# A change to a kernel

A Trainium2 kernel in raw Bass. Each change is traced through the code before it is run; then its result is given, and at the end why.

## The inputs

From the reference program:

~~~python
kernel_name = 'mk_xattn_ffn_d1_seqx_r2_e8ff2b'
~~~

The reference program's inputs, by name, type and shape:

~~~text
x: float32 [2, 2048, 512]
ctx_768: float32 [2, 77, 384]
L0_xattn_Wq: float32 [512, 1024]
L0_xattn_Wk: float32 [384, 1024]
L0_xattn_Wv: float32 [384, 1024]
L0_xattn_Wout: float32 [1024, 512]
L0_xattn_bout: float32 [512]
L0_ffn_W_r: float32 [512, 512]
L0_ffn_W_k: float32 [512, 512]
L0_ffn_W_v: float32 [512, 512]
L0_ffn_mu_r: float32 [512]
L0_ffn_mu_k: float32 [512]
~~~

## The kernel

This version passes the check below. Parts that the changes do not touch are left out, as marked.

~~~python
from contextlib import ExitStack
import concourse.bass as bass
from concourse import mybir
F32 = mybir.dt.float32
F32R = mybir.dt.float32r
ALU = mybir.AluOpType
ACT = mybir.ActivationFunctionType
X = mybir.AxisListType.X
P = 128
Q = 32
HEADS = 8
STRETCH = 1.5
EPS = 1e-5
BANK = 512
def xattn_ffn(nc, x, ctx_768, Wq, Wk, Wv, Wout, bout, W_r, W_k, W_v, mu_r, mu_k, out):
    batches, seq, D = x.shape
    C = ctx_768.shape[2]
    J = ctx_768.shape[0] * ctx_768.shape[1]
    inner = Wq.shape[1]
    DH = inner // HEADS
    assert DH == P and D == 4 * P and C % P == 0 and P < J < 2 * P
    DC = D // P
    CC = C // P
    TILES = batches * seq // P
    GROUP = 4
    GROUPS = TILES // GROUP
    PAIRS = TILES // 2
    GROUPS_PER_BATCH = seq // P // GROUP
    HPB = BANK // J
    HEAD_BANKS = [(b, min(b + HPB, HEADS)) for b in range(0, HEADS, HPB)]
# ... lines 31 to 36 stand in the diff
    BLOCKS = FULL + 2
    WIDE = BLOCKS * Q
    HIGH1, ONE1 = QK, QK + REST
    HIGH2, ONE2 = ONE1 + 1, ONE1 + 1 + REST
    assert Q < 2 * REST + 1 < 2 * Q and ONE2 < WIDE and FULL == 9
    HIGH_ROWS = ONE1 + 1 - (FULL + 1) * Q
    SPLIT = J // Q
    FIRST = J - SPLIT * Q
    assert 0 < FIRST < Q and Q - REST < REST
    P_GROUPS = [(0, 4), (4, 8), (8, BLOCKS)]
    EARLY = HEAD_BANKS[1][1]
# ... lines 48 to 52 left out
    p_dram = nc.dram_tensor("prob_rows", (TILES * P, 4 * WIDE), F32, kind="Internal").ap()
    x2_dram = nc.dram_tensor("x2_rows", (TILES * P, D), F32, kind="Internal").ap()
    with ExitStack() as stack:
# ... lines 56 to 62 left out
        def sb(name, shape, dt=F32, at=None):
            offset = cursor[0] if at is None else at
            if at is None:
                cursor[0] += size_of(shape)
            assert offset + size_of(shape) <= nc.sbuf_top, (name, offset, size_of(shape), nc.sbuf_top)
            return nc.alloc_sbuf_tensor_at(name, shape, dt, offset=offset)
        A_hi = sb("A_hi", [P, DC, HJ], F32R)
        A_lo = sb("A_lo", [P, DC, HJ], F32R)
# ... lines 71 to 74 left out
        at_ffn_weights = cursor[0]
        WT, turned_w = {}, {}
        for w in ("k", "r", "v"):
            hi, at_low = sb(f"W{w}T_hi", [P, DC, D], F32R), cursor[0]
            WT[w] = (hi, sb(f"W{w}T_lo", [P, DC, D], F32R))
            if w != "v":
                turned_w[w] = sb(f"W{w}T", [P, DC, D], at=at_low)
        x_in = [sb(f"x_in{i}", [P, D]) for i in range(4)]
        normed = sb("normed", [P, D])
# ... lines 84 to 88 left out
        xT_lo = sb("xT_lo", [P, DC, P], F32R, at=at_xT)
        probs = sb("probs", [P, 4, WIDE])
        probs_high = probs[:].bitcast(F32R)
        at_probs_handed = cursor[0]
# ... lines 93 to 97 left out
        pT_lo = sb("pT_lo", [P, FULL, P], F32R, at=at_pT_rows)
# ... lines 99 to 102 left out
        for w in "kr":
            at_mixed = cursor[0]
            mixed[w] = sb(f"x{w}", [P, DC, 2 * P])
            mixed_lo[w] = sb(f"x{w}_lo", [P, DC, 2 * P], F32R, at=at_mixed)
# ... lines 107 to 109 left out
        act_lo = sb("act_lo", [P, DC, 2 * P], F32R, at=at_act)
# ... lines 111 to 113 left out
        delta = [sb(f"delta{i}", [P, DC, P], at=at_gate + i * size_of([P, D])) for i in range(2)]
        at_xn2T = cursor[0]
        xn2T = sb("xn2T", [P, DC, 2 * P + 1])
        identity = sb("identity", [P, P])
# ... lines 118 to 123 left out
        stats1 = sb("stats1", [P, 2])
        var1 = sb("var1", [P, 1])
        rstd1 = sb("rstd1", [P, 1])
        shift1 = sb("shift1", [P, 1])
        raw2 = sb("raw2", [P, 6])
        stats2 = sb("stats2", [P, 2])
        var2 = sb("var2", [P, 1])
        rstd2 = sb("rstd2", [P, 1])
        shift2 = sb("shift2", [P, 1])
# ... lines 133 to 141 stand in the diff
                 "r": sb("raw_wr", [P, 4 * DC, P], at=at_raw + size_of([P, DC, D])),
                 "v": sb("raw_wv", [P, DC, D], at=at_act)}
        at = at_B
        kT = sb("kT", [P, HEADS, J], at=at)
        at += size_of([P, HEADS, J])
        ctx0 = sb("ctx0", [P, C], at=at)
        at += size_of([P, C])
        ctx1 = sb("ctx1", [J - P, C], at=at)
        at += size_of([P, C])
        wk = sb("wk", [P, CC, inner], at=at)
        at += size_of([P, CC, inner])
        wv = sb("wv", [P, CC, inner], at=at)
        assert at + size_of([P, CC, inner]) <= at_ffn_weights
        vT = sb("vT", [P, HEADS, J], at=at_pT)
        picked = sb("picked", [P, 4, 4, Q], at=at_pT_rows)
        bias_rows = sb("bias_rows", [P, D], at=at_pT_rows + size_of([P, 4, 4, Q]))
# ... lines 158 to 164 stand in the diff
        packed_rows = sb("packed_rows", [P, D], at=at_xn2T)
        def bank(name):
            return stack.enter_context(nc.psum_tensor(name, [P, BANK], F32))
        S = [bank(f"scores{i}") for i in range(3)]
        T = [bank(f"ffn{i}") for i in range(3)]
        O = bank("attended")
        XB = bank("spare")
        def sem(name):
            return stack.enter_context(nc.semaphore(name))
        ctx_loaded = sem("ctx_loaded")
        wk_loaded = [sem(f"wk_loaded{i}") for i in range(CC)]
        wq_loaded = [sem(f"wq_loaded{i}") for i in range(2)]
        wv_loaded, wout_loaded, mu_loaded = sem("wv_loaded"), sem("wout_loaded"), sem("mu_loaded")
        ffn_loaded = {w: sem(f"ffn_{w}_loaded") for w in "krv"}
        x_loaded = [sem(f"x_loaded{i}") for i in range(4)]
        stored = [sem(f"stored{i}") for i in range(4)]
        identity_zeroed, identity_ready = sem("identity_zeroed"), sem("identity_ready")
        consts_ready, rows_zeroed, high_marked, rows_marked = (
# ... lines 183 to 191 stand in the diff
            sem("picked_cleared"), sem("picked_ready"), sem("bias_cleared"), sem("bias_loaded"))
        B_done, B_hi_ready, B_ready = sem("B_done"), sem("B_hi_ready"), sem("B_ready")
        packed_rows_ready, packed_hi_ready, packed_lo_ready, packed_part_ready, packed_ready = (
            sem("packed_rows_ready"), sem("packed_hi_ready"), sem("packed_lo_ready"), sem("packed_part_ready"),
            sem("packed_ready"))
        W_turned, W_hi_ready, W_ready = sem("W_turned"), sem("W_hi_ready"), sem("W_ready")
        Wv_turned, Wv_hi_ready, Wv_ready = sem("Wv_turned"), sem("Wv_hi_ready"), sem("Wv_ready")
        raw1_ready, stats1_ready, var1_ready, rstd1_ready, shift1_ready, xn_ready = (
            sem("raw1_ready"), sem("stats1_ready"), sem("var1_ready"), sem("rstd1_ready"), sem("shift1_ready"),
# ... lines 201 to 249 left out
            step(GROUPS, 1)
        def x_view(rows):
            return rows[:].rearrange("p (c k) -> p c k", k=P)
        def in_quarters(rows):
            return rows[:].rearrange("p (c q i) -> p c q i", q=4, i=Q)
        def by_quarter(rows):
            return rows[:].rearrange("p (q c i) -> p c q i", q=4, i=Q)
        def head_columns(h):
# ... lines 258 to 273 stand in the diff
                sp.dma_start(x_in[i][:], xt[i * P:(i + 1) * P, :]).then_inc(x_loaded[i], 16)
            sp.dma_start(ctx0[:], ctx_rows[0:P, :]).then_inc(ctx_loaded, 16)
# ... lines 276 to 283 stand in the diff
            load_rows(wout, Wout, wout_loaded)
            load_x_in(2)
            def load_quarters(w, src):
                rows = src.rearrange("(b i) (q k) -> q i b k", i=Q, q=4)
                for q in range(4):
                    sp.dma_start(raw_w[w][q * Q:(q + 1) * Q, :, :], rows[q]).then_inc(ffn_loaded[w], 16)
            load_quarters("k", W_k)
            load_quarters("r", W_r)
            load_x_in(3)
            def load_bias():
                sp.wait_ge(bias_cleared, 1)
                bias = bout.rearrange("(a d) -> a d", a=1)
                for row in (ONE1 % Q, ONE2 % Q):
                    sp.dma_start(bias_rows[row:row + 1, :], bias).then_inc(bias_loaded, 16)
            def store_x(t):
                sp.wait_ge(xn_ready, t + 1)
                sp.dma_start(x_dram[bass.ds(t * P, P), :], normed[:]).then_inc(xn_stored, 16)
            def hand(dram, t, landed):
                rows = dram[bass.ds(t * P, P), :].rearrange("(r i) (q k) -> q i r k", i=Q, q=4)
                for q in range(4):
                    sp.dma_start(handed[q * Q:(q + 1) * Q, :].rearrange("i (r k) -> i r k", r=4), rows[q]
                                 ).then_inc(landed, 16)
            def hand_x(t):
                sp.wait_ge(xn_stored, 16 * (t - 1))
                if begun(t - 5):
                    sp.wait_ge(xn2T_ready, 2 if isinstance(t, int) and t == 5 else t - 3)
                elif begun(t - 3):
                    sp.wait_ge(x_turned, t)
                hand(x_dram, t, xn_handed)
            def store_probs(t):
                sp.wait_ge(probs_ready, t + 1)
                sp.dma_start(p_dram[bass.ds(t * P, P), :], probs[:].rearrange("p q k -> p (q k)")
                             ).then_inc(probs_stored, 16)
            def hand_probs(t):
                sp.wait_ge(probs_stored, 16 * (t + 1))
                if begun(t - 1):
                    sp.wait_ge(probs_turned, t)
                rows = p_dram[bass.ds(t * P, P), :].rearrange("(r i) (q k) -> q i r k", i=Q, q=4)
                for q in range(4):
                    sp.dma_start(probs_handed[q * Q:(q + 1) * Q, :, :], rows[q]).then_inc(probs_landed, 16)
            def store_x2(t):
                sp.wait_ge(xn2_ready, t + 1)
                sp.dma_start(x2_dram[bass.ds(t * P, P), :], normed2[:]).then_inc(xn2_stored, 16)
            def hand_x2(t):
                sp.wait_ge(xn2_stored, 16 * (t + 1))
                if not begun(t - 2):
                    sp.wait_ge(x_turned, 5)
                    if begun(t - 1):
                        sp.wait_ge(xn2T_ready, t)
                elif is_tile(t + 3):
                    sp.wait_ge(x_turned, t + 4)
                else:
                    sp.wait_ge(xn2T_ready, t)
                hand(x2_dram, t, xn2_handed)
            def load_x(t, slot):
                sp.wait_ge(x2_ready, t - 3)
                sp.dma_start(x_in[slot][:], xt[bass.ds(t * P, P), :]).then_inc(x_loaded[slot], 16)
            def store(q, j, slot):
                sp.wait_ge(out_ready, 2 * q + j + 1)
                sp.dma_start(yt[bass.ds((2 * q + j) * P, P), :], x2[slot][:]).then_inc(stored[slot], 16)
            def store_last():
                rows = yt[(TILES - 1) * P:TILES * P, :]
                for i in range(2):
                    cols = slice(i * D // 2, (i + 1) * D // 2)
                    sp.wait_ge(last_ready, i + 1)
                    sp.dma_start(rows[:, cols], x2[3][:, cols]).then_inc(stored[3], 16)
# ... lines 350 to 371 left out
            sp.dma_start(x_early[0][:], xt[4 * P:5 * P, :]).then_inc(early_loaded[0], 16)
            load_rows(raw_w["v"], W_v, ffn_loaded["v"])
            with nc.allow_non_contiguous_dma(reason="two vectors of 512 as columns"):
                for w, src in (("k", mu_k), ("r", mu_r)):
                    for q in range(4):
                        part = src[q * P:(q + 1) * P].rearrange("(k i) -> i k", i=Q)
                        sp.dma_start(mu[w][q * Q:(q + 1) * Q, :], part).then_inc(mu_loaded, 16)
            sp.dma_start(x_early[1][:], xt[5 * P:6 * P, :]).then_inc(early_loaded[1], 16)
            sp.wait_ge(consts_ready, 1)
# ... lines 381 to 400 left out
            turns(sp, step)
            store(PAIRS - 1, 0, 2)
            store_last()
            for i in range(4):
                sp.wait_ge(stored[i], 16 * (GROUPS + i // 3))
        @block.tensor
        def _(te):
# ... lines 408 to 411 left out
            def turn_x(t):
                te.wait_ge(xn_ready, t + 1)
                if begun(t - 1):
                    te.wait_ge(xT_ready, t)
                rows = normed2 if t else normed
                for c in range(DC):
                    last = te.transpose(O[:, c * P:(c + 1) * P], rows[:, c * P:(c + 1) * P], identity[:])
                last.then_inc(x_turned, 1)
            def scores(t):
                te.wait_ge(xT_ready, t + 1)
                hi, lo = x1T if isinstance(t, int) and t == 1 else (xT_hi, xT_lo)
# ... lines 423 to 429 stand in the diff
                            te.wait_ge(B_ready, FULL)
                        elif b == 1:
                            te.wait_ge(packed_ready, 1)
                        else:
                            te.wait_ge(packed_rows_ready, 1)
                    elif begun(t - 1):
                        te.wait_ge(exp_done, 3 * t + b - 2)
                    n0, n1 = h0 * J, h1 * J
                    for c in range(DC):
                        last = three_passes(banks[b][:, 0:n1 - n0], (hi[:, c, :], lo[:, c, :]),
                                            (A_hi[:, c, n0:n1], A_lo[:, c, n0:n1]), c == 0, c == DC - 1)
                    last.then_inc(scores_done, 1)
            def attend(t):
                if begun(t - 1):
                    te.wait_ge(x2_ready, t)
                for g, (c0, c1) in enumerate(P_GROUPS):
                    te.wait_ge(pT_ready, 3 * t + g + 1)
                    for c in range(c0, min(c1, FULL)):
                        if isinstance(t, int) and t == 0:
                            te.wait_ge(B_ready, c + 1)
                        three_passes(O[:], (pT_hi[:, c, :], pT_lo[:, c, :]), (B_hi[:, c, :], B_lo[:, c, :]),
# ... lines 451 to 453 left out
                te.matmul(O[:], pT_hi[:, FULL, :], B_packed[:, 0, :], start=False, stop=False)
                last = te.matmul(O[:], pT_hi[:, FULL + 1, :], B_packed[:, 1, :], start=False, stop=True)
                last.then_inc(attended, 1)
            def ffn_rows(bank, parts, j, weights, ready=None):
                for c in range(DC):
                    if ready and c % 2 == 0:
                        te.wait_ge(ready[0], ready[1] + c // 2)
                    rows = tuple(p[:, c, j * P:(j + 1) * P] for p in parts)
                    last = three_passes(bank[:], rows, tuple(w[:, c, :] for w in weights), c == 0, c == DC - 1)
                return last
            def gate_rows(q, j):
# ... lines 465 to 470 left out
                ffn_rows(T[0], (mixed_hi["r"], mixed_lo["r"]), j, WT["r"]).then_inc(r_done, 1)
            def key_columns(q):
                te.wait_ge(mixed_split["k"], 2 * q + 2)
                for j in range(2):
                    if begun(q - 1):
                        te.wait_ge(gated, 2 * q + j - 1)
                    for m in (2 * j, 2 * j + 1):
                        for c in range(DC):
                            cols = tuple(w[:, c, m * P:(m + 1) * P] for w in WT["k"])
                            last = three_passes(T[1 + j][:, (m % 2) * 2 * P:(m % 2 + 1) * 2 * P], cols,
# ... lines 481 to 483 left out
            def value_rows(q, j):
                te.wait_ge(square_ready, 2 * q + j + 1)
                ffn_rows(T[1 + j], (act_hi, act_lo), j, WT["v"], (act_split, 2 * q + 1)).then_inc(kv_done, 1)
            def turn_last_x2():
                te.wait_ge(xn2_ready, TILES)
                te.wait_ge(exp_done, 3 * TILES)
                for c in range(DC):
                    last = te.transpose(S[0][:, c * P:(c + 1) * P], normed2[:, c * P:(c + 1) * P], identity[:])
                last.then_inc(last_turned, 1)
            def last_value_rows():
                rows = tuple(a[:, :, P:2 * P] for a in (act_hi, act_lo))
                te.wait_ge(square_ready, 2 * PAIRS)
                for i, bank in enumerate(LAST_BANKS):
                    cols = slice(i * D // 2, (i + 1) * D // 2)
                    for c in range(DC):
                        last = three_passes(bank[:, 0:D // 2], tuple(r[:, c, :] for r in rows),
                                            tuple(w[:, c, cols] for w in WT["v"]), c == 0, c == DC - 1)
                    last.then_inc(last_done, 1)
            def turn_weights(w):
# ... lines 503 to 505 left out
                for c, bank in enumerate(W_BANKS):
                    for m in range(DC):
                        last = te.transpose(bank[:, m * P:(m + 1) * P], raw_w[w][:, m, c * P:(c + 1) * P], identity[:])
# ... lines 509 to 527 left out
            def values_out(c):
# ... lines 529 to 533 left out
                for q in range(4):
                    h = 2 * q if c < SPLIT else 2 * q + 1
                    if c == SPLIT:
                        cols = picked[:, q, 0, :]
                    elif c < FULL:
                        at = c * Q - (h % 2) * J
                        cols = vT[:, h, at:at + Q]
                    else:
                        cols = picked[:, q, 2 + c - FULL, :]
                    rows = bank[q * Q:(q + 1) * Q, :]
                    last = te.matmul(rows, cols, wout[:, 2 * q if c == SPLIT else h, :], start=True, stop=c != SPLIT)
                if c == SPLIT:
                    for q in range(4):
                        last = te.matmul(bank[q * Q:(q + 1) * Q, :], picked[:, q, 1, :], wout[:, 2 * q + 1, :],
                                         start=False, stop=True)
                last.then_inc(B_done, 1)
            def keep_busy(n):
                for _ in range(n):
                    te.matmul(T[0][:, 0:P], normed[:, 0:P], normed[:, 0:P], start=True, stop=True)
            te.wait_ge(busy_ready, 1)
            keep_busy(5)
# ... lines 555 to 613 stand in the diff
            te.wait_ge(vT_ready, 3)
            te.wait_ge(picked_ready, 1)
            for c in range(BLOCKS):
                values_out(c)
            scores(2)
            attend(0)
            turn_weights("v")
            scores(3)
            attend(1)
            turns(te, step)
        @block.scalar
        def _(act_e):
            copy = nc.scalar.copy
            def x_norm(t, slot):
                act_e.wait_ge(shift1_ready, t + 1)
                if begun(t - 3):
                    act_e.wait_ge(xn_stored, 16 * (t - 2))
                elif begun(t - 2):
                    act_e.wait_ge(x_turned, 1)
                to = x_view((normed, normed2)[t]) if turned_by_pe(t) else by_quarter(normed)
                rows = x_in[slot] if slot is not None else x_early[t - 4]
                rows = x_view(rows) if turned_by_pe(t) else in_quarters(rows)
                nc.scalar.activation(to, rows, ACT.Identity, bias=shift1[:], scale=rstd1[:]).then_inc(xn_ready, 1)
            def x2_norm(t, slot):
                act_e.wait_ge(shift2_ready, t + 1)
                if begun(t - 1):
                    act_e.wait_ge(xn2_stored, 16 * t)
                else:
                    act_e.wait_ge(x_turned, 2)
                to = in_quarters(normed2) if is_last(t) else normed2[:]
                rows = by_quarter(x2[slot]) if is_last(t) else x2[slot][:]
                nc.scalar.activation(to, rows, ACT.Identity, bias=shift2[:], scale=rstd2[:]).then_inc(xn2_ready, 1)
            def x_hi(t):
                act_e.wait_ge(x_turned, t + 1)
                if begun(t - 2):
                    act_e.wait_ge(scores_done, 3 * t)
                copy((x1T[0] if isinstance(t, int) and t == 1 else xT_hi)[:], x_view(O) if turned_by_pe(t) else xT[:]).then_inc(xT_hi_ready, 1)
            def exponentials(t, b):
                h0, h1 = HEAD_BANKS[b]
                if b == 0:
                    if begun(t - 1):
                        act_e.wait_ge(probs_stored, 16 * t)
                act_e.wait_ge(max_ready, 3 * t + b + 1)
                for h in range(h0, h1):
                    q, cols = head_columns(h)
                    last = nc.scalar.activation(probs[:, q, cols], score_banks(t)[b][:, (h - h0) * J:(h - h0 + 1) * J],
                                                ACT.Exp, bias=neg_max[:, h:h + 1], accum_out=row_sum[:, h:h + 1])
                last.then_inc(exp_done, 1)
            def normalise_early(t):
                act_e.wait_ge(inv_ready, 2 * t + 1)
                for h in range(EARLY):
                    q, cols = head_columns(h)
                    last = nc.scalar.mul(probs[:, q, cols], probs[:, q, cols], inv_sum[:, h:h + 1])
                last.then_inc(normalised_early, 1)
            def pack_hi(t):
                act_e.wait_ge(normalised_early, t + 1)
                act_e.wait_ge(normalised_late, t + 1)
                rest = probs[:, :, FULL * Q:QK]
                copy(probs_high[:, :, HIGH1:HIGH1 + REST], rest)
                copy(probs_high[:, :, HIGH2:HIGH2 + REST], rest).then_inc(high_ready, 1)
            def probs_hi(t, g):
                c0, c1 = P_GROUPS[g]
                if g == 0:
                    act_e.wait_ge(probs_turned, t + 1)
                    if begun(t - 1):
                        act_e.wait_ge(attended, t)
                copy(pT_hi[:, c0:c1, :], pT[:, c0:c1, :]).then_inc(pT_hi_ready, 1)
            def mixed_high(w, t, half):
                cols = slice(half * P, (half + 1) * P)
                act_e.wait_ge(mixed_ready[w], t + 1)
                copy(mixed_hi[w][:, :, cols], mixed[w][:, :, cols]).then_inc(mixed_hi_ready[w], 1)
            def squares_hi(q):
                if begun(q - 1):
                    act_e.wait_ge(kv_done, 2 * q)
                for j in range(2):
                    act_e.wait_ge(square_ready, 2 * q + j + 1)
                    copy(act_hi[:, 2 * j:2 * j + 2, :], act[:, 2 * j:2 * j + 2, :]).then_inc(act_hi_ready, 1)
            def squares(q, j):
                if j == 0 and begun(q - 1):
                    act_e.wait_ge(kv_done, 2 * q)
                act_e.wait_ge(k_done, 2 * q + j + 1)
                a = act[:, 2 * j:2 * j + 2, :]
                nc.scalar.activation(a, T[1 + j][:].rearrange("p (c k) -> p c k", k=2 * P), ACT.Relu
                                     ).then_inc(relu_ready, 1)
                act_e.wait_ge(relu_ready, 2 * q + j + 1)
                nc.scalar.activation(a, a, ACT.Square).then_inc(square_ready, 1)
            def open_gate(q, half, t):
                act_e.wait_ge(r_done, 2 * q + half + 1)
                if is_tile(t - 1) and not is_last(t - 1):
                    act_e.wait_ge(mixed_ready["r"], t)
                else:
                    act_e.wait_ge(out_ready, 2 * q - 1 + half)
                nc.scalar.activation(gate[half][:], T[0][:], ACT.Tanh, scale=0.5).then_inc(gate_ready, 1)
            def weights_hi(w):
                for c in range(DC):
                    if w == "v":
                        act_e.wait_ge(Wv_turned, c + 1)
                        nc.scalar.mul(WT[w][0][:, c, :], W_BANKS[c][:], 0.5).then_inc(Wv_hi_ready, 1)
                    else:
                        act_e.wait_ge(W_turned, DC * "kr".index(w) + DC)
                        copy(WT[w][0][:, c, :], turned_w[w][:, c, :]).then_inc(W_hi_ready, 1)
            def values_hi(c):
                act_e.wait_ge(B_done, c + 1)
                bank = B_BANKS[c % len(B_BANKS)]
                if c < FULL:
                    copy(B_hi[:, c, :], bank[:]).then_inc(B_hi_ready, 1)
                else:
                    copy(B_packed[:, 0, :], bank[:]).then_inc(packed_ready, 1)
            def packed_values_hi():
                act_e.wait_ge(packed_rows_ready, 1)
                copy(packed_high[:], packed_rows[:]).then_inc(packed_hi_ready, 1)
            def step(g, s):
# ... lines 726 to 742 left out
                if is_pair(q):
                    open_gate(q, half, t)
                if is_tile(t):
                    x2_norm(t, s)
                if is_tile(t + 1):
                    for i in range(3):
                        probs_hi(t + 1, i)
                if is_pair(q) and half == 0:
# ... lines 751 to 770 stand in the diff
                    x_norm(1, 1)
            x_hi(0)
            for b, (h0, h1) in enumerate(HEAD_BANKS):
                act_e.wait_ge(values_done, b + 1)
                copy(vT[:, h0:h1, :], V_BANKS[b][:, 0:(h1 - h0) * J].rearrange("p (h j) -> p h j", j=J)
                     ).then_inc(vT_ready, 1)
            x_norm(2, 2)
            x_hi(1)
# ... lines 779 to 831 left out
            turns(act_e, step, from_second=True)
        @block.vector
        def _(dve):
            v = nc.vector
            def low_part(dst, value, hi):
                return v.tensor_tensor(dst, value, hi.bitcast(F32), ALU.subtract)
            def statistics(rows, raw, stats, raw_ready, stats_ready, t):
                v.bn_stats(raw[:], rows[:]).then_inc(raw_ready, 1)
# ... lines 840 to 842 left out
            def x_statistics(t, slot, loads):
                if slot is None:
                    dve.wait_ge(early_loaded[t - 4], 16)
                else:
                    dve.wait_ge(x_loaded[slot], 16 * loads)
                if begun(t - 1):
                    dve.wait_ge(shift1_ready, t)
                statistics(x_in[slot] if slot is not None else x_early[t - 4], raw1, stats1, raw1_ready, stats1_ready, t)
            def turn_blocks(dst, src, width):
                blocks = "p (r k i) -> p r k i"
                return v.transpose(dst.rearrange("p k (r i) -> p r k i", i=Q),
                                   src.rearrange(blocks, r=4, k=width, i=Q))
# ... lines 855 to 858 left out
            def x_lo(t):
                dve.wait_ge(xT_hi_ready, t + 1)
                hi, lo = x1T if isinstance(t, int) and t == 1 else (xT_hi, xT_lo)
                low_part(lo[:], x_view(O) if turned_by_pe(t) else xT[:], hi[:]).then_inc(xT_ready, 1)
            def x2_turn(t, half, pair):
                if half == 1 and begun(pair - 1):
                    dve.wait_ge(halo_kept, pair)
                if is_last(t):
                    dve.wait_ge(last_turned, 1)
                    v.tensor_copy(xn2T[:, :, 1 + half * P:1 + (half + 1) * P], x_view(S[0])).then_inc(xn2T_ready, 1)
# ... lines 869 to 878 left out
            def probs_lo(t, g):
# ... lines 880 to 882 left out
                low_part(pT_lo[:, c0:c1, :], pT[:, c0:c1, :], pT_hi[:, c0:c1, :]).then_inc(pT_ready, 1)
            def maxima(t, b):
                h0, h1 = HEAD_BANKS[b]
                dve.wait_ge(scores_done, 3 * t + b + 1)
                v.tensor_reduce(neg_max[:, h0:h1], score_banks(t)[b][:, 0:(h1 - h0) * J].rearrange("p (h j) -> p h j", j=J),
                                X, ALU.max, negate=True).then_inc(max_ready, 1)
# ... lines 889 to 893 left out
            def normalise_late(t):
                dve.wait_ge(exp_done, 3 * t + 3)
                v.reciprocal(inv_sum[:, EARLY:HEADS], row_sum[:, EARLY:HEADS]).then_inc(inv_ready, 1)
                dve.wait_ge(inv_ready, 2 * t + 2)
                heads = probs[:, EARLY // 2, 0:QK].rearrange("p (h j) -> p h j", j=J)
                scale = inv_sum[:, EARLY:HEADS].unsqueeze(2).to_broadcast([P, HEADS - EARLY, J])
                v.tensor_tensor(heads, heads, scale, ALU.mult).then_inc(normalised_late, 1)
            def pack_lo(t):
                dve.wait_ge(high_ready, t + 1)
                rest = probs[:, :, FULL * Q:QK]
                low_part(rest, rest, probs_high[:, :, HIGH1:HIGH1 + REST]).then_inc(probs_ready, 1)
            def add_x(t, g, slot):
                dve.wait_ge(attended, t + 1)
                if begun(t - 4):
                    dve.wait_ge(stored[slot], 16 * g)
                v.tensor_tensor(x2[slot][:], O[:], x_in[slot][:], ALU.add).then_inc(x2_ready, 1)
# ... lines 910 to 912 left out
                statistics(x2[slot], raw2, stats2, raw2_ready, stats2_ready, t)
            def mixed_change(t, half):
                return x_view(normed) if is_last(t) else delta[1 - half][:]
            def mix_change(t, half, pair):
                cols, before = slice(1 + half * P, 1 + (half + 1) * P), slice(half * P, (half + 1) * P)
# ... lines 918 to 926 left out
                v.tensor_tensor(mixed_change(t, half), xn2T[:, :, cols], xn2T[:, :, before], ALU.subtract
                                ).then_inc(delta_ready, 1)
            def mix(w, t, half, pair):
                before = slice(half * P, (half + 1) * P)
# ... lines 931 to 937 left out
                for c in range(DC):
                    last = v.scalar_tensor_tensor(out=mixed[w][:, c, before], in0=change[:, c, :],
                                                  scalar=mu[w][:, c:c + 1], in1=xn2T[:, c, before],
                                                  op0=ALU.mult, op1=ALU.add)
                last.then_inc(mixed_ready[w], 1)
            def mixed_low(w, t, half):
                cols = slice(half * P, (half + 1) * P)
                dve.wait_ge(mixed_hi_ready[w], t + 1)
                low_part(mixed_lo[w][:, :, cols], mixed[w][:, :, cols], mixed_hi[w][:, :, cols]
                         ).then_inc(mixed_split[w], 1)
            def squares_lo(q):
                for j in range(2):
                    dve.wait_ge(act_hi_ready, 2 * q + j + 1)
                    low_part(act_lo[:, 2 * j:2 * j + 2, :], act[:, 2 * j:2 * j + 2, :],
                             act_hi[:, 2 * j:2 * j + 2, :]).then_inc(act_split, 1)
            def open_values(q, j):
                dve.wait_ge(gate_ready, 2 * q + j + 1)
                dve.wait_ge(kv_done, 2 * q + j + 1)
                v.scalar_tensor_tensor(out=gate[j][:], in0=gate[j][:], scalar=1.0, in1=T[1 + j][:],
                                       op0=ALU.add, op1=ALU.mult).then_inc(gated, 1)
            def last_rows():
                dve.wait_ge(gate_ready, 2 * PAIRS)
                for i, bank in enumerate(LAST_BANKS):
                    cols = slice(i * D // 2, (i + 1) * D // 2)
                    dve.wait_ge(last_done, i + 1)
                    v.scalar_tensor_tensor(out=gate[1][:, cols], in0=gate[1][:, cols], scalar=1.0,
                                           in1=bank[:, 0:D // 2], op0=ALU.add, op1=ALU.mult).then_inc(last_gated, 1)
                    dve.wait_ge(last_gated, i + 1)
                    v.tensor_tensor(x2[3][:, cols], gate[1][:, cols], x2[3][:, cols], ALU.add).then_inc(last_ready, 1)
            def weights_turn(w, blocks):
                dve.wait_ge(ffn_loaded[w], 64)
                to = turned_w[w][:].rearrange("p k (b r i) -> p b r k i", r=4, i=Q)
                for b in blocks:
                    rows = raw_w[w][:, 4 * b:4 * b + 4, :].rearrange("p r (k i) -> p r k i", i=Q)
                    v.transpose(to[:, b], rows).then_inc(W_turned, 1)
            def weights_lo(w, chunks=range(DC)):
                for c in chunks:
                    hi, lo = WT[w][0][:, c, :], WT[w][1][:, c, :]
                    if w == "v":
                        dve.wait_ge(Wv_hi_ready, c + 1)
                        v.scalar_tensor_tensor(out=lo, in0=W_BANKS[c][:], scalar=0.5, in1=hi.bitcast(F32),
                                               op0=ALU.mult, op1=ALU.subtract).then_inc(Wv_ready, 1)
                    else:
                        dve.wait_ge(W_hi_ready, DC * "kr".index(w) + c + 1)
                        low_part(lo, turned_w[w][:, c, :], hi).then_inc(W_ready, 1)
            def values_lo(c):
                dve.wait_ge(B_hi_ready, c + 1)
                low_part(B_lo[:, c, :], B_BANKS[c % len(B_BANKS)][:], B_hi[:, c, :]).then_inc(B_ready, 1)
            def pack_values():
                dve.wait_ge(bias_loaded, 32)
                dve.wait_ge(B_done, BLOCKS)
                v.tensor_tensor(packed_rows[:], B_BANKS[(FULL + 1) % len(B_BANKS)][:], bias_rows[:], ALU.add
                                ).then_inc(packed_rows_ready, 1)
            def pack_values_lo():
                dve.wait_ge(packed_hi_ready, 1)
                dve.wait_ge(rows_marked, 1)
                low_part(packed_part[:], packed_rows[:], packed_high[:]).then_inc(packed_lo_ready, 1)
                dve.wait_ge(packed_lo_ready, 1)
                v.tensor_scalar(packed_part[:], packed_part[:], low_rows[:], None, ALU.mult).then_inc(packed_part_ready, 1)
                dve.wait_ge(packed_part_ready, 1)
                v.scalar_tensor_tensor(out=B_packed[:, 1, :], in0=packed_high[:].bitcast(F32), scalar=high_rows[:],
                                       in1=packed_part[:], op0=ALU.mult, op1=ALU.add).then_inc(packed_ready, 1)
            def step(g, s):
                t, q, half = place(g, s)
                pair = q if half == 0 else q + 1
                if comes_in_steps(t + 3):
                    x_statistics(t + 3, (s + 3) % 4, g + (s + 3) // 4 + 1)
# ... lines 1005 to 1028 left out
                    x_lo(t + 3)
                if is_tile(t + 2):
                    pack_lo(t + 2)
                if is_tile(t):
                    add_x(t, g, s)
                if is_tile(t + 1):
                    probs_turn(t + 1)
                    for i in range(3):
                        probs_lo(t + 1, i)
# ... lines 1038 to 1061 stand in the diff
            weights_turn("k", range(0, 2))
            maxima(0, 0)
            weights_turn("k", range(2, 4))
            maxima(0, 1)
            x_statistics(3, 3, 1)
            maxima(0, 2)
            weights_turn("r", range(0, 2))
            inverse_early(0)
# ... lines 1070 to 1090 left out
            x_statistics(4, None, 1)
# ... lines 1092 to 1094 left out
            x_statistics(5, None, 1)
# ... lines 1096 to 1146 left out
        def _(pool):
            gp = nc.gpsimd
            def inverse_root(stats, var, rstd, shift, stats_ready, var_ready, rstd_ready, shift_ready, norm_ready, n):
# ... lines 1150 to 1153 left out
                gp.tensor_scalar(var[:], stats[:, 1:2], EPS, 1.0, ALU.add, ALU.mult).then_inc(var_ready, 1)
# ... lines 1155 to 1158 left out
                gp.tensor_scalar(shift[:], stats[:, 0:1], rstd[:], -1.0, ALU.mult, ALU.mult).then_inc(shift_ready, 1)
# ... lines 1160 to 1173 left out
            def output(q, j, slot):
                pool.wait_ge(gated, 2 * q + j + 1)
                gp.tensor_tensor(x2[slot][:], gate[j][:], x2[slot][:], ALU.add).then_inc(out_ready, 1)
            def pick_columns():
# ... lines 1178 to 1180 left out
                rest = quarter[:, :, FULL * Q:QK]
                high1, high2 = HIGH1 - FULL * Q, HIGH2 - (FULL + 1) * Q
                gp.tensor_copy(picked[:, :, 0, 0:FIRST], quarter[:, :, SPLIT * Q:J])
                gp.tensor_copy(picked[:, :, 1, FIRST:Q], quarter[:, :, J:(SPLIT + 1) * Q])
                gp.tensor_copy(picked[:, :, 2, 0:REST], rest)
                gp.tensor_copy(picked[:, :, 2, high1:Q], rest[:, :, 0:Q - high1])
                gp.tensor_copy(picked[:, :, 3, 0:REST - (Q - high1)], rest[:, :, Q - high1:REST])
# ... lines 1188 to 1200 left out
            gp.memset(identity[:], 0.0).then_inc(identity_zeroed, 1)
            pool.wait_ge(identity_zeroed, 1)
            gp.affine_select(out=identity[:], in_=identity[:], compare_op=ALU.not_equal, fill=1.0, base=0,
# ... lines 1204 to 1211 left out
            for q in range(4):
                last = gp.memset(high_rows[q * Q:q * Q + HIGH_ROWS, :], 1.0)
            last.then_inc(high_marked, 1)
            pool.wait_ge(high_marked, 1)
            gp.tensor_scalar(low_rows[:], high_rows[:], -1.0, 1.0, ALU.mult, ALU.add).then_inc(rows_marked, 1)
# ... lines 1217 to 1248 left out
~~~

## The check

Each version is built for the chip and then run in the instruction-level simulator with its race detector on. The run must end, and the outputs must be finite and agree with the reference within bounds. A version can fail by a data race, a semaphore race, a deadlock, NaN or inf, wrong values, a read of memory that it has not written, or a refusal by the build. The simulator fills memory that was never written with NaN and refuses most reads of bytes that still belong to an earlier tile.

## Change 1, to the kernel above

~~~diff
--- before.py
+++ after.py
@@ -31,6 +31,7 @@
     assert len(HEAD_BANKS) == 3 and GROUPS_PER_BATCH == 4
     SCALE = float(DH) ** -0.5
     HJ = HEADS * J
+    KJ = J + 1
     QK = 2 * J
     FULL = QK // Q
     REST = QK - FULL * Q
@@ -133,9 +134,8 @@
         neg_max = sb("neg_max", [P, HEADS])
         row_sum = sb("row_sum", [P, HEADS])
         inv_sum = sb("inv_sum", [P, HEADS])
-        key_sum = sb("key_sum", [P, HEADS])
         key_shift = sb("key_shift", [P, HEADS])
-        wq = sb("wq", [P, DC, inner], at=at_ffn_weights)
+        wq = sb("wq", [P, 4 * DC, inner // 4], at=at_ffn_weights)
         wqT = sb("wqT", [P, HEADS, D], at=at_ffn_weights + size_of([P, DC, inner]))
         at_raw = at_ffn_weights + 2 * size_of([P, DC, inner])
         raw_w = {"k": sb("raw_wk", [P, 4 * DC, P], at=at_raw),
@@ -158,7 +158,7 @@
         x_early = [sb(f"x_early{i}", [P, D], at=at_x2 + (3 - i) * size_of([P, D])) for i in range(2)]
         wout = sb("wout", [P, HEADS, D], at=at_mix)
         assert at_mix + size_of([P, HEADS, D]) <= at_act
-        ctxT = sb("ctxT", [P, CC, J], at=at_probs_handed)
+        ctxT = sb("ctxT", [P, CC, KJ], at=at_probs_handed)
         x1T = (sb("x1T_hi", [P, DC, P], F32R, at=at_gate), sb("x1T_lo", [P, DC, P], F32R, at=at_gate + size_of([P, D])))
         packed_high = sb("packed_high", [P, D], F32R, at=at_gate)
         packed_part = sb("packed_part", [P, D], at=at_gate + size_of([P, D]))
@@ -183,9 +183,8 @@
             sem("consts_ready"), sem("rows_zeroed"), sem("high_marked"), sem("rows_marked"))
         early_loaded = [sem(f"early_loaded{i}") for i in range(2)]
         busy_ready, ctxT_turned, ctxT_ready = sem("busy_ready"), sem("ctxT_turned"), sem("ctxT_ready")
-        keys_done, keys_summed, keys_shifted, kT_ready, wq_turned = (
-            sem("keys_done"), sem("keys_summed"), sem("keys_shifted"), sem("kT_ready"), sem("wq_turned"))
-        wqT_even_ready, wqT_odd_ready = sem("wqT_even_ready"), sem("wqT_odd_ready")
+        keys_done, keys_shifted, kT_ready, wq_turned = (
+            sem("keys_done"), sem("keys_shifted"), sem("kT_ready"), sem("wq_turned"))
         A_done, A_hi_ready, A_ready = sem("A_done"), sem("A_hi_ready"), sem("A_ready")
         values_done, vT_ready = sem("values_done"), sem("vT_ready")
         picked_cleared, picked_ready, bias_cleared, bias_loaded = (
@@ -258,16 +257,15 @@
             return h // 2, slice((h % 2) * J, (h % 2 + 1) * J)
         def score_banks(t):
             return T if isinstance(t, int) and t == 1 else S
-        WQ_BANKS = T + [XB]
-        A_BANKS = [S, T]
-        V_BANKS = [XB, T[0], T[1]]
+        A_BANKS = [[S[0], S[1], O, T[0]], [T[1], T[2], XB, S[2]]]
+        V_BANKS = [T[0], XB, T[1]]
         B_BANKS = [S[0], S[1], S[2], XB]
         LAST_BANKS = [T[2], S[1]]
         W_BANKS = [T[2], XB, T[0], T[1]]
         block = stack.enter_context(nc.Block())
         @block.sync
         def _(sp):
-            wq_rows = Wq.rearrange("(c p) n -> p c n", p=P)
+            wq_rows = Wq.rearrange("(b i) (q n) -> q i b n", i=Q, q=4)
             def load_rows(dst, src, loaded):
                 sp.dma_start(dst[:], src.rearrange("(c p) n -> p c n", p=P)).then_inc(loaded, 16)
             def load_x_in(i):
@@ -276,8 +274,9 @@
             for c in range(CC):
                 sp.dma_start(wk[:, c, :], Wk[c * P:(c + 1) * P, :]).then_inc(wk_loaded[c], 16)
             for i in range(2):
-                cols = slice(4 * i * P, 4 * (i + 1) * P)
-                sp.dma_start(wq[:, :, cols], wq_rows[:, :, cols]).then_inc(wq_loaded[i], 16)
+                half = slice(2 * DC * i, 2 * DC * (i + 1))
+                for q in range(4):
+                    sp.dma_start(wq[q * Q:(q + 1) * Q, half, :], wq_rows[q][:, half, :]).then_inc(wq_loaded[i], 16)
             load_x_in(0)
             load_rows(wv, Wv, wv_loaded)
             load_x_in(1)
@@ -423,7 +422,6 @@
                 banks = score_banks(t)
                 for b, (h0, h1) in enumerate(HEAD_BANKS):
                     if isinstance(t, int) and t == 1:
-                        te.wait_ge(A_ready, 3 * DC)
                         te.wait_ge(vT_ready, 3)
                     elif isinstance(t, int) and t == 2:
                         if b == 0:
@@ -555,59 +553,56 @@
             te.wait_ge(identity_ready, 1)
             te.wait_ge(ctx_loaded, 32)
             for c in range(CC):
-                te.transpose(XB[:, c * J:c * J + P], ctx0[:, c * P:(c + 1) * P], identity[:])
+                te.transpose(XB[:, c * KJ:c * KJ + P], ctx0[:, c * P:(c + 1) * P], identity[:])
             for c in range(CC):
-                last = te.transpose(XB[:, c * J + P:(c + 1) * J], ctx1[:, c * P:(c + 1) * P],
-                                    identity[0:J - P, 0:J - P])
+                te.transpose(XB[:, c * KJ + P:c * KJ + J], ctx1[:, c * P:(c + 1) * P], identity[0:J - P, 0:J - P])
+            for c in range(CC):
+                total = XB[:, c * KJ + J:(c + 1) * KJ]
+                te.matmul(total, ctx0[:, c * P:(c + 1) * P], normed[:, 0:1], start=True, stop=False)
+                last = te.matmul(total, ctx1[:, c * P:(c + 1) * P], normed[0:J - P, 0:1], start=False, stop=True)
             last.then_inc(ctxT_turned, 1)
             keep_busy(2)
             te.wait_ge(ctxT_ready, 1)
             for c in range(CC):
                 te.wait_ge(wk_loaded[c], 16)
-                for b, (h0, h1) in enumerate(HEAD_BANKS):
-                    for h in range(h0, h1):
-                        last = te.matmul(S[b][:, (h - h0) * J:(h - h0 + 1) * J], wk[:, c, h * P:(h + 1) * P],
-                                         ctxT[:, c, :], start=(c == 0 and h == h0), stop=(c == CC - 1 and h == h1 - 1))
+                for b, (s0, s1) in enumerate(HEAD_BANKS):
+                    for slot in range(s0, s1):
+                        for q in range(4):
+                            at = (2 * q + slot // 4) * P + slot % 4 * Q
+                            last = te.matmul(S[b][q * Q:(q + 1) * Q, (slot - s0) * KJ:(slot - s0 + 1) * KJ],
+                                             wk[:, c, at:at + Q], ctxT[:, c, :],
+                                             start=(c == 0 and slot == s0), stop=(c == CC - 1 and slot == s1 - 1))
                     if c == CC - 1:
                         last.then_inc(keys_done, 1)
-            for h in range(HEADS):
-                te.wait_ge(wq_loaded[h // 4], 16)
-                if WQ_BANKS[h % len(WQ_BANKS)] is XB:
+            for c in range(DC):
+                if c == 1:
                     te.wait_ge(ctxT_ready, 1)
-                if h >= len(WQ_BANKS):
-                    n = h - len(WQ_BANKS)
-                    te.wait_ge((wqT_even_ready, wqT_odd_ready)[n % 2], n // 2 + 1)
-                for c in range(DC):
-                    last = te.transpose(WQ_BANKS[h % len(WQ_BANKS)][:, c * P:(c + 1) * P],
-                                        wq[:, c, h * P:(h + 1) * P], identity[:])
-                last.then_inc(wq_turned, 1)
-            for c in range(DC):
                 if c >= 2:
-                    te.wait_ge(A_ready, 3 * (c - 1))
-                for b, (h0, h1) in enumerate(HEAD_BANKS):
-                    if c == 0:
-                        te.wait_ge(kT_ready, b + 1)
-                        te.wait_ge(wqT_even_ready, (h1 + 1) // 2)
-                        te.wait_ge(wqT_odd_ready, h1 // 2)
-                    if c == 1 and b == 0:
-                        te.wait_ge(wqT_even_ready, HEADS // 2)
-                        te.wait_ge(wqT_odd_ready, HEADS // 2)
-                    for h in range(h0, h1):
-                        last = te.matmul(A_BANKS[c % 2][b][:, (h - h0) * J:(h - h0 + 1) * J],
-                                         wqT[:, h, c * P:(c + 1) * P], kT[:, h, :], start=True, stop=True)
-                    last.then_inc(A_done, 1)
+                    te.wait_ge(A_ready, 4 * (c - 1))
+                for e in range(2):
+                    te.wait_ge(wq_turned, 2 * c + e + 1)
+                    for b in range(4):
+                        slot = 4 * e + b
+                        if c == 0:
+                            te.wait_ge(kT_ready, 3 if e or b == 3 else slot // HPB + 1)
+                        for q in range(4):
+                            rows = slice(q * Q, (q + 1) * Q)
+                            last = te.matmul(A_BANKS[c % 2][q][:, e * J:(e + 1) * J],
+                                             wqT[rows, slot, c * P:(c + 1) * P], kT[rows, slot, :],
+                                             start=b == 0, stop=b == 3)
+                last.then_inc(A_done, 1)
+            te.wait_ge(A_ready, 4 * (DC - 2) + 3)
             turn_x(0)
             te.wait_ge(wv_loaded, 16)
             for b, (h0, h1) in enumerate(HEAD_BANKS):
-                if b:
-                    te.wait_ge(A_ready, 3 * (DC - 1) + b)
+                te.wait_ge(A_ready, 4 * (DC - 1) + (0, 3, 3)[b])
                 for h in range(h0, h1):
                     for c in range(CC):
                         last = te.matmul(V_BANKS[b][:, (h - h0) * J:(h - h0 + 1) * J], wv[:, c, h * P:(h + 1) * P],
-                                         ctxT[:, c, :], start=(c == 0), stop=(c == CC - 1))
+                                         ctxT[:, c, 0:J], start=(c == 0), stop=(c == CC - 1))
                 last.then_inc(values_done, 1)
             turn_x(1)
-            te.wait_ge(A_ready, 3 * DC)
+            te.wait_ge(A_ready, 4 * DC)
             scores(0)
             scores(1)
             te.wait_ge(wout_loaded, 16)
@@ -751,20 +746,17 @@
                     squares(q, 0)
             nc.scalar.dma_start(ctx1[:], ctx_rows[P:J, :]).then_inc(ctx_loaded, 16)
             act_e.wait_ge(ctxT_turned, 1)
-            copy(ctxT[:], XB[:, 0:CC * J].rearrange("p (c j) -> p c j", j=J)).then_inc(ctxT_ready, 1)
+            copy(ctxT[:], XB[:, 0:CC * KJ].rearrange("p (c j) -> p c j", j=KJ)).then_inc(ctxT_ready, 1)
             for b, (h0, h1) in enumerate(HEAD_BANKS):
                 act_e.wait_ge(keys_shifted, b + 1)
                 for h in range(h0, h1):
-                    last = nc.scalar.activation(kT[:, h, :], S[b][:, (h - h0) * J:(h - h0 + 1) * J], ACT.Identity,
+                    last = nc.scalar.activation(kT[:, h, :], S[b][:, (h - h0) * KJ:(h - h0) * KJ + J], ACT.Identity,
                                                 bias=key_shift[:, h:h + 1], scale=STRETCH * SCALE)
                 last.then_inc(kT_ready, 1)
-            for h in range(1, HEADS, 2):
-                act_e.wait_ge(wq_turned, h + 1)
-                copy(wqT[:, h, :], WQ_BANKS[h % len(WQ_BANKS)][:]).then_inc(wqT_odd_ready, 1)
             for c in range(DC):
-                for b, (h0, h1) in enumerate(HEAD_BANKS):
-                    act_e.wait_ge(A_done, 3 * c + b + 1)
-                    copy(A_hi[:, c, h0 * J:h1 * J], A_BANKS[c % 2][b][:, 0:(h1 - h0) * J]).then_inc(A_hi_ready, 1)
+                act_e.wait_ge(A_done, c + 1)
+                for q in range(4):
+                    copy(A_hi[:, c, q * QK:(q + 1) * QK], A_BANKS[c % 2][q][:, 0:QK]).then_inc(A_hi_ready, 1)
                 if c == 0:
                     x_norm(0, 0)
                 if c == 2:
@@ -1038,24 +1030,38 @@
                 if is_pair(q) and half == 1:
                     open_values(q, 0)
             v.memset(normed[:, 0:P], 1.0).then_inc(busy_ready, 1)
-            for b, (h0, h1) in enumerate(HEAD_BANKS):
+            def keys_shift(b):
+                h0, h1 = HEAD_BANKS[b]
                 dve.wait_ge(keys_done, b + 1)
-                v.tensor_reduce(key_sum[:, h0:h1], S[b][:, 0:(h1 - h0) * J].rearrange("p (h j) -> p h j", j=J),
-                                X, ALU.add).then_inc(keys_summed, 1)
-                dve.wait_ge(keys_summed, b + 1)
-                v.tensor_scalar(key_shift[:, h0:h1], key_sum[:, h0:h1], (1.0 - STRETCH) * SCALE / J, None, ALU.mult
+                totals = S[b][:, 0:(h1 - h0) * KJ].rearrange("p (h j) -> p h j", j=KJ)[:, :, J]
+                v.tensor_scalar(key_shift[:, h0:h1], totals, (1.0 - STRETCH) * SCALE / J, None, ALU.mult
                                 ).then_inc(keys_shifted, 1)
-            for h in range(0, HEADS, 2):
-                dve.wait_ge(wq_turned, h + 1)
-                v.tensor_copy(wqT[:, h, :], WQ_BANKS[h % len(WQ_BANKS)][:]).then_inc(wqT_even_ready, 1)
+            def queries_turn(c, e):
+                dve.wait_ge(wq_loaded[c // 2], 64)
+                to = wqT[:, 4 * e:4 * e + 4, c * P:(c + 1) * P].rearrange("p b (r i) -> p r b i", i=Q)
+                rows = wq[:, 4 * c:4 * c + 4, e * P:(e + 1) * P].rearrange("p r (b i) -> p r b i", i=Q)
+                v.transpose(to, rows).then_inc(wq_turned, 1)
+            def product_lo(c):
+                for q in range(4):
+                    dve.wait_ge(A_hi_ready, 4 * c + q + 1)
+                    low_part(A_lo[:, c, q * QK:(q + 1) * QK], A_BANKS[c % 2][q][:, 0:QK],
+                             A_hi[:, c, q * QK:(q + 1) * QK]).then_inc(A_ready, 1)
+            queries_turn(0, 0)
+            keys_shift(0)
+            queries_turn(0, 1)
+            keys_shift(1)
+            keys_shift(2)
+            for c in (1, 2):
+                for e in range(2):
+                    queries_turn(c, e)
             x_statistics(0, 0, 1)
-            for c in range(DC):
-                for b, (h0, h1) in enumerate(HEAD_BANKS):
-                    dve.wait_ge(A_hi_ready, 3 * c + b + 1)
-                    low_part(A_lo[:, c, h0 * J:h1 * J], A_BANKS[c % 2][b][:, 0:(h1 - h0) * J],
-                             A_hi[:, c, h0 * J:h1 * J]).then_inc(A_ready, 1)
-                if c == 1:
-                    x_statistics(1, 1, 1)
+            for c in range(2):
+                product_lo(c)
+            for e in range(2):
+                queries_turn(3, e)
+            product_lo(2)
+            x_statistics(1, 1, 1)
+            product_lo(3)
             x_lo(0)
             x_statistics(2, 2, 1)
             x_lo(1)
~~~

### Trace

1. Hunks in order.
 - Constants: `KJ = J + 1`.
 - SBUF: `key_sum` is removed and `wq` becomes `[P, 4 * DC, inner // 4]`. `ctxT` widens to KJ.
 - Semaphores: `keys_summed`, `wqT_even_ready` and `wqT_odd_ready` are removed.
 - Banks: `WQ_BANKS` is removed, `A_BANKS` becomes two sets of four, `V_BANKS` is reordered.
 - SP: Wq arrives by quarters, four DMAs per half.
 - PE `scores`: one A_ready wait is dropped for t == 1.
 - PE main: context totals go to XB, keys go by quadrant to S, A is by row tile, and new A_ready counts appear.
 - ACT: strides of KJ, wqT copies removed, four A_hi copies per c.
 - DVE: keys_shift reads a total column, queries_turn transposes wq, product_lo runs four per c.

2. Sizes. FULL == 9 and 16 < REST < 32 put J between 153 and 159; the passing code needs CC*J within one 512-column bank, so CC is at most 3. With J = 154 as an example, KJ = 155, HPB = 3 and HEAD_BANKS is (0,3), (3,6), (6,8). Three slots of 155 give 465 columns, which fits. At most a dozen bytes are added to `ctxT`, while `key_sum` is dropped; no space question follows.

3. Is the ones column written before the PE reads it? `v.memset(normed[:, 0:P], 1.0).then_inc(busy_ready, 1)` precedes, and PE does `te.wait_ge(busy_ready, 1)`. The later overwrite by `x_norm(0, 0)` comes after ACT's `act_e.wait_ge(A_done, c + 1)`, hence after those matmuls. Closed.

4. XB totals. For each c, one start=True matmul writes column c*KJ+J and a start=False matmul follows at once on the same column. The start clears bits over the bank, not data (the Trainium skill, PSUM page), and no other group is open. Columns 0 to CC*KJ are all written before ctxT copies them. Closed.

5. Wq layout. `"(b i) (q n) -> q i b n"` puts Wq[32·blk+i', 256q+n] on partition 32q+i'. queries_turn(c, e) transposes 32×32 blocks, so wqT[32q+i, 4e+b, 128c+32r+i'] holds column 256q+128e+32b+i, which is head 2q+e, depth 32b+i. Half 0 holds blocks 0 to 7, thus c = 0, 1, matching `wq_loaded[c // 2], 64` with four DMAs of 16. The operands have the same four-dimensional form as in weights_turn. Closed.

6. Keys. For slot = 4e+b, `at = (2 * q + slot // 4) * P + slot % 4 * Q` picks head 2q+e, depth 32b. The output goes to rows 32q of S[slot's bank]. The start flag is set once per quadrant, at c = 0 and slot s0; later slots find clear bits and overwrite, then accumulate for c > 0. The zero region is bank × quadrant, so the four quadrants stay apart. key_shift is per slot, from column J of each KJ span. The values agree.

7. Product values. Bank q gets head 2q+e at columns e*J, summed over b = 0..3, with e = 0 finished before e = 1 starts. ACT copies to q*QK, which equals h*J for h = 2q+e. Row tiles q go to four different banks, as that page requires. Values are right if the operands and banks are free.

8. Are the c = 0 banks free? `A_BANKS[0]` is [S[0], S[1], O, T[0]]. S[0] and S[1] hold keys. Readers of S[b] are DVE `totals = S[b][...]` after keys_done b+1, then ACT `nc.scalar.activation(kT[:, h, :], S[b][...])` after keys_shifted b+1, ending in kT_ready.
 Trip c = 0, e = 0, b = 0: PE waits wq_turned ≥ 1, then `te.wait_ge(kT_ready, 3 if e or b == 3 else slot // HPB + 1)`. Slot is 0, so the value is 1. kT_ready = 1 says only that ACT finished with S[0].
 The inner loop then runs all four q: q = 0 writes S[0] columns 0..J, which is free; q = 1 writes S[1] columns 0..J with start=True. S[1] still holds the keys of slots 3 to 5.

9. Does any other wait order that S[1] write? wq_turned ≥ 1 comes from queries_turn(0, 0), which DVE issues before keys_shift(0). DVE's keys_shift(1) comes after queries_turn(0, 1), and PE asks for the second turn only at e = 1. ACT's reads of S[1] start only after `act_e.wait_ge(keys_shifted, 2)`, and kT_ready reaches 2 after them. PE asks for kT_ready 3 first at b = 3, after three writes (b = 0, 1, 2) into S[1]. A_ready is not waited for at c = 0. So nothing orders PE's writes of S[1] behind the DVE and ACT reads of it. ACT releases PE with the increment on its last S[0] activation and has up to three activations on S[1] ahead of it, while PE goes straight on to write there. The same bank and all quadrants are used by two engines, which the PSUM page calls a collision. The old code waited kT_ready b+1 before writing bank b, so each wait covered its own bank.

10. Remaining places. S[2] is first used at c = 1, q = 3, after kT_ready 3. XB at c = 1 has the ctxT_ready wait. Reuse at c = 2, 3 waits A_ready 4 and 8, covering all four readers. turn_x(0) on O waits 11, covering c = 2, q = 2. V banks: T[0] waits 12; XB and T[1] wait 15, covering c = 3, q = 0 and 2. scores(0) waits 16.

11. Cycle check. The DVE order turns c = 0..2, product_lo(0), product_lo(1), turns c = 3, product_lo(2). PE needs wq_turned 7 and 8 only at c = 3 and A_ready 4 at c = 2. product_lo(1) needs PE's c = 1, whose turns are already issued. No cycle appears. wqT and A_lo have sound waits too.

12. Weighing. The unordered write of S[1] in step 8 is the first fault met; it rests on printed lines and exists on every schedule. Overwritten keys would also spoil values, but the detector meets the conflicting accesses earlier. The forecast is a data race on PSUM bank S[1] between PE's first A products and the DVE and ACT reads of the keys.

Verdict before the run: it fails with a data race (chance of passing: 4 in 100).

### Result

The version failed with a data race.

~~~text
PsumBankConflict: PSUM bank conflict (core 0): PE WRITE(scores1) and the earlier DVE READ(scores1) both use PSUM bank 1, partitions 0-31, and nothing orders them: the earlier instruction is DVE instruction #5 and engine PE is only synchronized with DVE instructions through #3.
Prior Instruction I-3603 : DVE TensorScalarPtr wait:S[keys_done]>=2 out=[dt.float32@key_shift_115_set+3:[[8, 128], [1, 3]]] in=[dt.float32@scores1_set+154:[[512, 128], [155, 3]], -0.0002869751547023326] op0=AluOpType.mult reverse0=False op1=AluOpType.bypass reverse1=False apply_transpose=False is_tensor_scalar_addr=False is_scalar_tensor_tensor=False is_tensor_tensor_scan=False negate_second_output=False  update:S[keys_shifted]++1
Current Instruction I-891 :  PE Matmult out=[dt.float32@scores1_set:[[512, 128], [1, 154]]] in=[dt.float32@kT_121_set+39424:[[1232, 32], [1, 154]], dt.float32@wqT_117_set+131072:[[4096, 32], [1, 128]]] start_tensor_calc=True stop_tensor_calc=False tile_size=(32, 128) tile_position=(32, 0) 
~~~

## Trying a fix

Steps 8 and 9 found it. DVE instruction #5 is `keys_shift(1)`, reading three totals from `scores1_set+154`. The PE line is the q = 1 product at tile_position (32, 0); `kT_ready` 1 orders PE only through #3, `keys_shift(0)`. Its wait needs 2.

~~~diff
--- before.py
+++ after.py
@@ -585,5 +585,5 @@
                         slot = 4 * e + b
                         if c == 0:
-                            te.wait_ge(kT_ready, 3 if e or b == 3 else slot // HPB + 1)
+                            te.wait_ge(kT_ready, 3 if e or b == 3 else 2)
                         for q in range(4):
                             rows = slice(q * Q, (q + 1) * Q)
~~~

`kT_ready` at 2 follows ACT's last S[1] activation, which follows `keys_shifted` 2 and thus DVE #5, so both readers precede the first product. O and T[0] hold no unread data then, and S[2] first serves at c = 1, after `kT_ready` 3. No cycle arises: ACT and DVE reach that count without any A product. The remaining risk is a hidden fault in the later bank reuse, whose counts of 4, 8, 11, 12, 15 and 16 check out. Chance of passing: 88 in 100.

The patched version passed the check.

The patched version passed, so the simulator finds the bank reuse ordered and the values within bounds; it was not run on a chip. The patch cures the fault and keeps both bank lists. It gives up one overlap: the q = 0 product into S[0] now also waits for the S[1] readers, where a wait for 2 just before q = 1 would keep it. The printed lines show no other place to mend.

## Why change 1 failed

The rule is that two engines' accesses to one PSUM bank and quadrant must be ordered; the Trainium skill's PSUM page states it. Before the change, the product loop waited for `kT_ready, b + 1` before it wrote bank b, so each wait covered the last reader of its own bank.

A chip could go wrong: the page reports that accesses that overlap in time give error 1004 and wrong reads, and the keys of slot 3 can be overwritten before ACT has read them: the products that come before the wait for 3 write columns 0 to 153 of S[1], which hold that slot alone.

The trace in hindsight. Steps 8 and 9 decided it, and both hold. Step 7 is loose in one place: q*QK alone equals h*J only for e = 0, and the offset e*J inside the bank supplies the rest for e = 1. Step 9's counts hold: slots 0, 1 and 2 all wait for 1, so three writes reach S[1] before the wait for 3. Step 2's example J = 154 is the message's own size. The message names the DVE read; the ACT reads that the trace also names belong to the same fault. The patched version keeps the quarter layout of Wq, the total column, the transposes and the bank lists, so its pass bears out in the simulator the values of steps 4 to 7 and the bank reuse and counts of step 10.

To carry over. When an output loop changes so that one trip writes several PSUM banks, check for each bank that the wait before its first write covers that bank's last reader, not just the bank of the operand being consumed.
